# A change to a kernel

A Trainium2 kernel in Tile for eight cores. Each change is traced through the code before it is run; then its result is given, and at the end why.

## The inputs

From the reference program:

~~~python
kernel_name = 'mk_sandwich_d2_jaxref_r8_917bb6'
~~~

The reference program's inputs, by name, type and shape, before any split over the cores:

~~~text
L0_attn_x: bfloat16 [2, 1024, 256]
L0_attn_wq_codes: bfloat16 [256, 2048]
L0_attn_wq_scales: bfloat16 [8, 2048]
L0_attn_bq: bfloat16 [2048]
L0_attn_wk_codes: bfloat16 [256, 2048]
L0_attn_wk_scales: bfloat16 [8, 2048]
L0_attn_bk: bfloat16 [2048]
L0_attn_wv_codes: bfloat16 [256, 2048]
L0_attn_wv_scales: bfloat16 [8, 2048]
L0_attn_bv: bfloat16 [2048]
L0_attn_wo_codes: bfloat16 [2048, 256]
L0_attn_wo_scales: bfloat16 [64, 256]
L0_attn_bo: bfloat16 [256]
L0_ffn_gate_w: bfloat16 [704, 256]
L0_ffn_up_w: bfloat16 [704, 256]
L0_ffn_down_w: bfloat16 [256, 704]
L0_ffn_gate_s: bfloat16 [704]
L0_ffn_up_s: bfloat16 [704]
L0_ffn_down_s: bfloat16 [256]
L1_attn_w_attn: bfloat16 [256, 768]
L1_attn_b_attn: bfloat16 [768]
L1_attn_w_proj: bfloat16 [256, 256]
L1_attn_b_proj: bfloat16 [256]
L1_ffn_gate_w: bfloat16 [16, 256]
L1_ffn_Wg: bfloat16 [16, 256, 128]
L1_ffn_Wu: bfloat16 [16, 256, 128]
L1_ffn_Wd: bfloat16 [16, 128, 256]
L1_ffn_sWg: bfloat16 [256, 256]
L1_ffn_sWu: bfloat16 [256, 256]
L1_ffn_sWd: bfloat16 [256, 256]
~~~

## The kernel

This version passes the check below. Parts that the changes do not touch are left out, as marked.

~~~python
import math
from concourse import mybir
import concourse.bass as bass
AF = mybir.ActivationFunctionType
OP = mybir.AluOpType
BF = mybir.dt.bfloat16
F32 = mybir.dt.float32
I32 = mybir.dt.int32
ALL = ("core_a", "core_b", "hbm")
G8 = [list(range(8))]
EPS = 1e-5
def input_shard_spec():
    return {
        "L0_attn_wq_codes": (None, ALL), "L0_attn_wq_scales": (None, ALL), "L0_attn_bq": (ALL,),
        "L0_attn_wk_codes": (None, ALL), "L0_attn_wk_scales": (None, ALL), "L0_attn_bk": (ALL,),
        "L0_attn_wv_codes": (None, ALL), "L0_attn_wv_scales": (None, ALL), "L0_attn_bv": (ALL,),
    }
def kernel(tc, ins, outs):
    nc = tc.nc
    V, S, T, P, SY = nc.vector, nc.scalar, nc.tensor, nc.gpsimd, nc.sync
    x = ins["L0_attn_x"]
    out = outs[0]
    with tc.sbuf_pool(name="cst", bufs=1) as cst, tc.sbuf_pool(name="wk", bufs=2) as wk, \
            tc.sbuf_pool(name="sm", bufs=2) as sm, tc.psum_pool(name="ps", bufs=2) as ps:
        def psS(dt=F32, w=1024):
            return ps.tile([128, w], dt, name="psS", tag="S", bufs=2)
        def psW(shape, dt=F32):
            return ps.tile(shape, dt, name="psW", tag="W", bufs=2)
        def psA(shape, dt=F32):
            return ps.tile(shape, dt, name="psA", tag="A", bufs=1)
        def psB(shape, dt=F32):
            return ps.tile(shape, dt, name="psB", tag="B", bufs=1)
        turn = [0, True]
        def psF(shape, dt=F32):
            turn[0] += 1
            return psB(shape, dt) if turn[1] and turn[0] % 3 == 0 else psW(shape, dt)
        identb = cst.tile([128, 128], BF, name="identb")
        identf = cst.tile([128, 128], F32, name="identf")
        maskb = cst.tile([128, 128], BF, name="maskb")
        onesr = cst.tile([1, 128], BF, name="onesr")
        nhalf = cst.tile([128, 8], F32, name="nhalf")
        P.memset(nhalf[:], -0.5)
        P.memset(identb[:], 0.0)
        P.affine_select(out=identb[:], in_=identb[:], compare_op=OP.not_equal, fill=1.0, base=0,
                        pattern=[[-1, 128]], channel_multiplier=1)
        P.memset(onesr[:], 1.0)
        P.memset(maskb[:], 0.0)
        P.affine_select(out=maskb[:], in_=maskb[:], compare_op=OP.is_ge, fill=-1e30, base=0,
                        pattern=[[1, 128]], channel_multiplier=-1)
        xb = [cst.tile([128, 8, 256], BF, name=f"xb{b}") for b in range(2)]
# ... lines 51 to 54 left out
        def load_w(m):
            wc[m] = cst.tile([128, 2, 256], BF, name=f"wc{m}")
            scl[m] = cst.tile([128, 256], BF, name=f"scl{m}")
            SY.dma_start(out=wc[m][:], in_=ins[f"L0_attn_w{m}_codes"][:, :].rearrange("(p n) f -> p n f", p=128))
            SY.dma_start(out=scl[m][:], in_=ins[f"L0_attn_w{m}_scales"][:, :].unsqueeze(1).to_broadcast([8, 16, 256]))
        load_w("k")
        load_w("q")
        bqk = cst.tile([128, 2, 2], BF, name="bqk")
# ... lines 63 to 65 left out
        bvb = cst.tile([128, 256], BF, name="bvb")
# ... lines 67 to 70 left out
        bqkf = cst.tile([128, 2, 2], F32, name="bqkf")
        warm = psW([128, 512])
        wsrc = cst.tile([128, 512], BF, name="wsrc")
        P.memset(wsrc[:], 0.0)
        for _ in range(15):
            T.matmul(warm[:], identb[:], wsrc[:], start=True, stop=True)
        gT = cst.tile([128, 2, 704], BF, name="gT")
        uT = cst.tile([128, 2, 704], BF, name="uT")
        dT = cst.tile([128, 6, 256], BF, name="dT")
# ... lines 80 to 85 left out
        rgT = cst.tile([128, 2, 16], BF, name="rgT")
        SY.dma_start_transpose(out=rgT[:], in_=ins["L1_ffn_gate_w"][:, :])
        guc = cst.tile([128, 2, 6], BF, name="guc")
        dsb = cst.tile([128, 256], BF, name="dsb")
# ... lines 90 to 93 left out
        woc = cst.tile([128, 16, 256], BF, name="woc")
        wos = wk.tile([128, 16, 256], BF, name="wos", tag="Pt", bufs=5)
# ... lines 96 to 99 left out
        bor = cst.tile([1, 256], BF, name="bor")
        SY.dma_start(out=bor[:], in_=ins["L0_attn_bo"][:].unsqueeze(0))
        pid = SY.partition_id()
        xo = [cst.tile([128, 256], BF, name=f"xo{b}") for b in range(2)]
        for b in range(2):
            SY.dma_start(out=xo[b][:], in_=x[b, bass.ds(pid * 128, 128), :])
        wa = cst.tile([128, 2, 3, 32], BF, name="wa")
# ... lines 107 to 110 left out
        ba = cst.tile([64, 2], BF, name="ba")
# ... lines 112 to 115 left out
        bvl = cst.tile([128, 32], BF, name="bvl")
        SY.dma_start(out=bvl[:], in_=bav[2, bass.ds(pid * 32, 32)].partition_broadcast(128))
        wp = cst.tile([128, 2, 256], BF, name="wp")
        SY.dma_start(out=wp[:], in_=ins["L1_attn_w_proj"][:, :].rearrange("(n p) f -> p n f", p=128))
        bpr = cst.tile([1, 256], BF, name="bpr")
        SY.dma_start(out=bpr[:], in_=ins["L1_attn_b_proj"][:].unsqueeze(0))
        Wg = cst.tile([128, 18, 2, 128], BF, name="Wg")
        Wu = cst.tile([128, 18, 2, 128], BF, name="Wu")
        Wd = cst.tile([128, 18, 256], BF, name="Wd")
        for e0 in range(0, 16, 4):
# ... lines 126 to 137 left out
        waq = cst.tile([128, 2, 2, 64], BF, name="waq")
        baf = cst.tile([64, 2], F32, name="baf")
        rgTf = cst.tile([128, 2, 16], F32, name="rgTf")
        def wprep(m):
            V.tensor_tensor(w[m][:], wc[m][:], scl[m][:].unsqueeze(1).to_broadcast([128, 2, 256]), OP.mult)
        gsf = cst.tile([128, 6], F32, name="gsf")
        guf = cst.tile([128, 6], F32, name="guf")
        def prep_wo():
            for i in range(0, 16, 2):
                V.tensor_tensor(wo[:, i:i + 2, :], woc[:, i:i + 2, :], wos[:, i:i + 2, :], OP.mult)
                yield 0, 500, 450
        def prep_rest():
            P.tensor_scalar(gsf[:], guc[:, 0, :], 0.5, None, OP.mult)
            P.tensor_tensor(guf[:], gsf[:], guc[:, 1, :], OP.mult)
            yield 300
            for i in range(6):
                P.tensor_scalar(dT[:, i, :], dT[:, i, :], guf[:, i:i + 1], None, OP.mult)
                yield 900
                P.tensor_tensor(dT[:, i, :], dT[:, i, :], dsb[:], OP.mult)
                yield 625
        def prep_l1():
            P.memset(waq[:], 0.0)
            for h in range(2):
                P.tensor_copy(waq[:, :, :, 32 * h:32 * h + 16], wa[:, :, 0:2, 16 * h:16 * h + 16])
            yield 600
            P.tensor_copy(baf[:], ba[:])
            P.tensor_copy(rgTf[:], rgT[:])
            P.tensor_copy(identf[:], identb[:])
            yield 500
        rl0 = cst.tile([128, 2, 2, 8], F32, name="rl0")
        rl1 = cst.tile([128, 2, 8, 2], F32, name="rl1")
        def rstd_of(mv, n):
            ve = sm.tile([128, n], F32, name="ve", tag=f"ve{n}")
            V.tensor_scalar(ve[:], mv[:, :, 1], EPS, None, OP.add)
            rs = sm.tile([128, n], F32, name="rs", tag=f"rs{n}")
            P.tensor_tensor(rs[:], ve[:], nhalf[:, 0:n], OP.pow)
            return rs
        def ln_stats(src):
            st = sm.tile([128, 6], F32, name="st")
            V.bn_stats(st[:], src)
            mv = sm.tile([128, 1, 2], F32, name="mv")
            V.bn_aggr(mv[:, 0, :], st[:])
            return mv, rstd_of(mv, 1)
        def ln_apply(dst, src, mv, rs):
            V.tensor_scalar(dst, src, mv[:, 0, 0:1], rs[:, 0:1], OP.subtract, OP.mult)
        def a2a(dst, src, pat, stream, kind):
            with tc.collective(replica_groups=G8, shared_outs=[dst], sems=1, stream=stream) as cc:
                (recv,) = cc.sems
                inc = cc.remote_dma_broadcast_einops(dst, src, remote_sem=recv, **{kind: pat})
                cc.wait_inc(recv, inc, acquire=[dst])
        qT, kT, vA, xTs = {}, {}, {}, {}
        def l0_ln(b):
            early = b == 0
            xn = xb[b]
            st = sm.tile([128, 8, 6], F32, name="st8", bufs=2)
            mv = sm.tile([128, 8, 2], F32, name="mv8", bufs=2)
            nm = sm.tile([128, 8], F32, name="nm8", bufs=2)
            xT = wk.tile([128, 2, 1024], BF, name="xT")
            xTs[b] = xT
            rs = [None, None]
            def stats(hf):
                for i in range(hf * 4, hf * 4 + 4):
                    V.bn_stats(st[:, i, :], xb[b][:, i, :])
                for i in range(hf * 4, hf * 4 + 4):
                    V.bn_aggr(mv[:, i, :], st[:, i, :])
                rs[hf] = rstd_of(mv[:, hf * 4:hf * 4 + 4, :], 4)
            def norm(hf):
                r = rs[hf]
                if early:
                    V.scalar_tensor_tensor(nm[:, hf * 4:hf * 4 + 4], mv[:, hf * 4:hf * 4 + 4, 0], -1.0, r[:], OP.mult, OP.mult)
                for i in range(4):
                    ii = hf * 4 + i
                    if early and i >= 2:
                        S.activation(out=xn[:, ii, :], in_=xb[b][:, ii, :], func=AF.Identity,
                                     scale=r[:, i:i + 1], bias=nm[:, ii:ii + 1])
                    else:
                        V.tensor_scalar(xn[:, ii, :], xb[b][:, ii, :], mv[:, ii, 0:1], r[:, i:i + 1], OP.subtract, OP.mult)
            def trans(hf):
                pt = psF([128, 2, 512], BF)
                for i in range(4):
                    for c in range(2):
                        T.transpose(pt[:, c, i * 128:i * 128 + 128], xn[:, hf * 4 + i, :].rearrange("p (d n) -> p n d", n=2)[:, c, :], identb[:])
                if early:
                    S.copy(xT[:, 0, hf * 512:hf * 512 + 512], pt[:, 0, :])
                    V.tensor_copy(xT[:, 1, hf * 512:hf * 512 + 512], pt[:, 1, :])
                else:
                    V.tensor_copy(xT[:, :, hf * 512:hf * 512 + 512], pt[:])
            qT[b] = wk.tile([128, 2, 1024], BF, name="qT")
            kT[b] = wk.tile([128, 2, 1024], BF, name="kT")
            vA[b] = wk.tile([128, 8, 2, 130], BF, name="vA")
# ... lines 228 to 258 left out
        tail_pv = []
        def flush_pv():
            while tail_pv:
                tail_pv.pop(0)()
        def l0_qk(b, h, todo, act=()):
            for (m, hf) in todo:
                dst, j = (kT[b], 1) if m == "k" else (qT[b], 0)
                pm = psF([128, 512])
                for c in range(2):
                    T.matmul(pm[:], w[m][:, c, h * 128:h * 128 + 128], xTs[b][:, c, hf * 512:hf * 512 + 512],
                             start=c == 0, stop=c == 1)
                if (m, hf) in act:
                    S.activation(out=dst[:, h, hf * 512:hf * 512 + 512], in_=pm[:], func=AF.Identity,
                                 bias=bqkf[:, j, h:h + 1])
                else:
                    V.tensor_scalar(dst[:, h, hf * 512:hf * 512 + 512], pm[:], bqkf[:, j, h:h + 1], None, OP.add)
                flush_pv()
                yield 430, 300, 0 if (m, hf) in act else 700
        def l0_v(b):
            for i2 in range(4):
                pm = psF([128, 2, 256])
                for i in range(2):
                    for c in range(2):
                        T.matmul(pm[:, i, :], xTs[b][:, c, (i2 * 2 + i) * 128:(i2 * 2 + i) * 128 + 128], w["v"][:, c, :],
                                 start=c == 0, stop=c == 1)
                for i in range(2):
                    V.tensor_tensor(vA[b][:, i2 * 2 + i, :, 0:128], pm[:, i, :].rearrange("p (h d) -> p h d", h=2),
                                    bvb[:].rearrange("p (h d) -> p h d", h=2), OP.add)
                flush_pv()
                yield 430, 300, 700
        OT, OR, Pts = {}, {}, {}
        SC0 = 1.0 / math.sqrt(128.0)
        def l0_s(b, h, j):
            Pts[b, h, j] = wk.tile([128, 8, 512], BF, name="Pt", tag="Pt", bufs=5)
            for kk in range(4):
                s = psS()
                for i in range(2):
                    kt = kk * 2 + i
                    T.matmul(s[:, i * 512:i * 512 + 512], kT[b][:, h, kt * 128:kt * 128 + 128],
                             qT[b][:, h, j * 512:j * 512 + 512], start=True, stop=True)
                S.activation(out=Pts[b, h, j][:, kk * 2:kk * 2 + 2, :].rearrange("p a q -> p (a q)"), in_=s[:], func=AF.Exp, scale=SC0)
                yield 427, 904
        def l0_pv(b, h, j):
            if (h, j) == (0, 0):
                OT[b] = [wk.tile([128, 8, 128], BF, name=f"OT{hh}", bufs=1) for hh in range(2)]
            Pt = Pts[b, h, j]
            for q2 in range(2):
                bank = psF([128, 512])
                pa = bank[:, 0:260].rearrange("p (i d) -> p i d", i=2)
                pt = bank[:, 384:512].bitcast(BF).rearrange("p (i d) -> p i d", i=2)
                q0 = j * 4 + q2 * 2
                for i in range(2):
                    for kt in range(8):
                        T.matmul(pa[:, i, 0:129], Pt[:, kt, (q2 * 2 + i) * 128:(q2 * 2 + i) * 128 + 128], vA[b][:, kt, h, 0:129],
                                 start=kt == 0, stop=kt == 7)
                    if i == 0:
                        flush_pv()
                V.reciprocal(rl0[:, b, h, q0:q0 + 2], pa[:, :, 128])
                on = sm.tile([128, 2, 128], BF, name="on")
                V.tensor_tensor(on[:], pa[:, :, 0:128],
                                rl0[:, b, h, q0:q0 + 2].unsqueeze(2).to_broadcast([128, 2, 128]), OP.mult)
                def fin(pt=pt, on=on, q0=q0):
                    for i in range(2):
                        T.transpose(pt[:, i, :], on[:, i, :], identb[:])
                    V.tensor_copy(OT[b][h][:, q0:q0 + 2, :], pt)
                tail_pv.append(fin)
                yield 1010, 0, 620
        def l0_send(b, h):
            flush_pv()
            OR[b, h] = wk.tile([128, 8, 128], BF, name="OR", tag="OR", bufs=2)
            a2a(OR[b, h][:], OT[b][h][:], "R p S f -> S p R f", f"o{h}", "rearrange")
            yield 112, 2300
        x2, hR = {}, {}
        def res_ln(a, xin, dst):
            mv, rs = ln_stats(a)
            yield 0, 1600
            z = sm.tile([128, 256], F32, name="z")
            V.scalar_tensor_tensor(z[:], a, rs[:, 0:1], xin, OP.mult, OP.add)
            mv2, rs2 = ln_stats(z[:])
            yield 0, 2000
            ln_apply(dst, z[:], mv2, rs2)
            yield 0, 500
            return z, mv, rs
        def res_fix(xo_, z, mv, rs):
            mr = sm.tile([128, 1], F32, name="mr")
            V.tensor_tensor(mr[:], mv[:, 0, 0:1], rs[:, 0:1], OP.mult)
            V.tensor_scalar(xo_, z[:], mr[:, 0:1], None, OP.subtract)
        def l0_post(b):
            pa = psA([128, 256])
            T.matmul(pa[:], onesr[:], bor[:], start=True, stop=False)
            for hd in range(2):
                if hd == 1:
                    while ("send", b, 1) not in done:
                        yield 0, 300
                    yield 0, max(0, done[("send", b, 1)] - clk[0])
                for r in range(8):
                    T.matmul(pa[:], OR[b, hd][:, r, :], wo[:, 2 * r + hd, :], start=False, stop=hd == 1 and r == 7)
                yield 860, 150
            h = sm.tile([128, 256], BF, name="h")
            z, mv, rs = yield from res_ln(pa[:], xo[b][:], h[:])
            pt = psA([128, 2, 128], BF)
            for c in range(2):
                T.transpose(pt[:, c, :], h[:, c * 128:c * 128 + 128], identb[:])
            hT = sm.tile([128, 2, 128], BF, name="hT")
            V.tensor_copy(hT[:], pt[:])
            x1 = sm.tile([128, 256], F32, name="x1")
            yield 110, 450
            hh = sm.tile([128, 6, 128], BF, name="hh")
            for g3 in range(2):
                gu = psS()
                pg = gu[:, 0:384].rearrange("p (i t) -> p i t", i=3)
                pu = gu[:, 512:896].rearrange("p (i t) -> p i t", i=3)
                for (pp, W) in ((pg, gT), (pu, uT)):
                    for i in range(3):
                        it = g3 * 3 + i
                        i0 = it * 128 if it < 5 else 576
                        for c in range(2):
                            T.matmul(pp[:, i, :], W[:, c, i0:i0 + 128], hT[:, c, :], start=c == 0, stop=c == 1)
                th = sm.tile([128, 3, 128], BF, name="th")
                for i in range(3):
                    S.activation(out=th[:, i, :], in_=pg[:, i, :], func=AF.Tanh, scale=gsf[:, g3 * 3 + i:g3 * 3 + i + 1])
                if g3 == 0:
                    res_fix(x1[:], z, mv, rs)
                a = sm.tile([128, 3, 128], BF, name="a")
                V.scalar_tensor_tensor(a[:], th[:], 1.0, pg, OP.add, OP.mult)
                V.tensor_tensor(hh[:, g3 * 3:g3 * 3 + 3, :], pu, a[:], OP.mult)
                yield 670, 1300 if g3 else -10000, 1000, 760
            while "rest" not in done:
                yield 0, 300
            pa = psA([128, 256])
            for it in range(6):
                lo = 0 if it < 5 else 64
                T.matmul(pa[:], hh[lo:128, it, :], dT[lo:128, it, :], start=it == 0, stop=it == 5)
            yield 640, 150
            h = sm.tile([128, 256], BF, name="h")
            z, mv, rs = yield from res_ln(pa[:], x1[:], h[:])
            pt = psA([128, 2, 128], BF)
            for c in range(2):
                T.transpose(pt[:, c, :], h[:, c * 128:c * 128 + 128], identb[:])
            hT = sm.tile([128, 2, 128], BF, name="hTs")
            V.tensor_copy(hT[:], pt[:])
            x2[b] = wk.tile([128, 256], F32, name="x2")
            hR[b] = wk.tile([128, 8, 256], BF, name="hR", tag="R8", bufs=2)
            a2a(hR[b][:], hT[:].rearrange("p c t -> p (c t)"), "R p f -> S p R f", "h", "repeat")
            res_fix(x2[b][:], z, mv, rs)
            yield 110, 3300
        yR, q1, k1, v1, P1 = {}, {}, {}, {}, {}
        def l1_qkv(b):
            q = q1[b] = wk.tile([64, 1024], BF, name="q1", tag="qT")
            k = k1[b] = wk.tile([64, 1024], BF, name="k1", tag="kT")
            v = v1[b] = wk.tile([128, 8, 2, 18], BF, name="v1")
            P.memset(v[:, :, :, 16:17], 1.0)
            hv = hR[b][:].rearrange("p r (c t) -> p r c t", c=2)
            for hf in range(2):
                for (dst, j) in ((k, 1), (q, 0)):
                    pm = psW([64, 512])
                    for c in range(2):
                        T.matmul(pm[:], waq[:, c, j, :], hv[:, hf * 4:hf * 4 + 4, c, :], start=c == 0, stop=c == 1)
                    if j == 0:
                        S.activation(out=dst[:, hf * 512:hf * 512 + 512], in_=pm[:], func=AF.Identity, bias=baf[:, j:j + 1])
                    else:
                        V.tensor_scalar(dst[:, hf * 512:hf * 512 + 512], pm[:], baf[:, j:j + 1], None, OP.add)
                    yield 430, 300, 0 if j == 0 else 700
                pv = psW([128, 4, 32])
                for r in range(4):
                    for c in range(2):
                        T.matmul(pv[:, r, :], hv[:, hf * 4 + r, c, :], wa[:, c, 2, :], start=c == 0, stop=c == 1)
                V.tensor_tensor(v[:, hf * 4:hf * 4 + 4, :, 0:16], pv[:].rearrange("p r (h d) -> p r h d", h=2),
                                bvl[:].rearrange("p (h d) -> p h d", h=2).unsqueeze(1).to_broadcast([128, 4, 2, 16]), OP.add)
                yield 250, 250
        def l1_s(b, j):
            P1[b, j] = [wk.tile([128, 4, 2, 512], BF, name="P1", tag="Pt", bufs=5) for _ in range(j + 1)]
            for kt in range(4 * j + 4):
                q0 = max(0, kt * 128 - j * 512)
                wd = 512 - q0
                diag = kt >= 4 * j
                s = psS()
                for h in range(2):
                    if diag:
                        T.matmul(s[:, h * 512:h * 512 + 128], identb[:], maskb[:], start=True, stop=False)
                cuts = [(0, 128, False), (128, wd, True)] if diag else [(0, wd, True)]
                for (a0, a1, st) in cuts:
                    if a0 < a1:
                        for h in range(2):
                            T.matmul(s[:, h * 512 + a0:h * 512 + a1], k1[b][32 * h:32 * h + 16, kt * 128:kt * 128 + 128],
                                     q1[b][32 * h:32 * h + 16, j * 512 + q0 + a0:j * 512 + q0 + a1], start=st, stop=True,
                                     tile_position=(32 * h, 0))
                S.activation(out=P1[b, j][kt // 4][:, kt % 4, :, q0:512], in_=s[:].rearrange("p (h q) -> p h q", h=2)[:, :, 0:wd],
                             func=AF.Exp, scale=0.25)
                yield 100 + wd * 0.5, 70 + wd * 1.67
        yS = {}
        def l1_pv(b, j):
            if j == 0:
                yS[b] = wk.tile([128, 8, 2, 16], BF, name="y")
            pa = psW([128, 4, 2, 18])
            for q in range(4):
                qt = 4 * j + q
                for h in range(2):
                    for kt in range(qt + 1):
                        T.matmul(pa[:, q, h, 0:17], P1[b, j][kt // 4][:, kt % 4, h, q * 128:q * 128 + 128], v1[b][:, kt, h, 0:17],
                                 start=kt == 0, stop=kt == qt)
            V.reciprocal(rl1[:, b, 4 * j:4 * j + 4, :], pa[:, :, :, 16])
            V.tensor_tensor(yS[b][:, 4 * j:4 * j + 4, :, :], pa[:, :, :, 0:16],
                            rl1[:, b, 4 * j:4 * j + 4, :].unsqueeze(3).to_broadcast([128, 4, 2, 16]), OP.mult)
            if j == 1:
                yR[b] = wk.tile([128, 8, 32], BF, name="yR")
                a2a(yR[b][:], yS[b][:].rearrange("p s h d -> p s (h d)"), "R p S f -> S p R f", "y", "rearrange")
            yield (1600 if j else 700), (2300 if j else 0)
        def l1_post(b):
# ... lines 468 to 474 left out
            yT = sm.tile([128, 2, 128], BF, name="yT")
# ... lines 476 to 481 left out
            x3 = sm.tile([128, 256], F32, name="x3")
            h = sm.tile([128, 256], F32, name="hf", bufs=1)
# ... lines 484 to 488 left out
            hT = sm.tile([128, 2, 128], BF, name="hTm")
            V.tensor_copy(hT[:], pt[:])
            hTf = sm.tile([128, 2, 128], F32, name="hTf")
            S.copy(hTf[:], pt[:])
            yield 500, 450
            hh = sm.tile([128, 18, 128], BF, name="hm", bufs=2)
            def group(e0):
                n = 2 if e0 == 16 else 4
                gu = psS()
                pg = gu[:, 0:n * 128].rearrange("p (e t) -> p e t", e=n)
                pu = gu[:, 512:512 + n * 128].rearrange("p (e t) -> p e t", e=n)
                for (pp, W) in ((pg, Wg), (pu, Wu)):
                    for i in range(n):
                        for c in range(2):
                            T.matmul(pp[:, i, :], W[:, e0 + i, c, :], hT[:, c, :], start=c == 0, stop=c == 1)
                a = sm.tile([128, 4, 128], BF, name="am")
                if last:
                    S.activation(out=a[:, 0:n, :], in_=pg, func=AF.Silu)
                    uc = sm.tile([128, 4, 128], BF, name="thm")
                    S.copy(uc[:, 0:n, :], pu)
                    V.tensor_tensor(hh[:, e0:e0 + n, :], uc[:, 0:n, :], a[:, 0:n, :], OP.mult)
                else:
                    th = sm.tile([128, 4, 128], BF, name="thm")
                    S.activation(out=th[:, 0:n, :], in_=pg, func=AF.Tanh, scale=0.5)
                    V.scalar_tensor_tensor(a[:, 0:n, :], th[:, 0:n, :], 1.0, pg, OP.add, OP.mult)
                    V.tensor_tensor(hh[:, e0:e0 + n, :], pu, a[:, 0:n, :], OP.mult)
            pr = bank([128, 16])
            for c in range(2):
                T.matmul(pr[:], hTf[:, c, :], rgTf[:, c, :], start=c == 0, stop=c == 1)
            sg = sm.tile([128, 16], F32, name="sg")
            S.activation(out=sg[:], in_=pr[:], func=AF.Tanh, scale=0.5)
            group(0)
            res_fix(x3[:], z, mv, rs)
            yield 1100, 300, 1400, 1080
            V.tensor_scalar(sg[:], sg[:], 1.0, 0.5, OP.add, OP.mult)
            m8 = sm.tile([128, 8], F32, name="m8")
            V.max(m8[:], sg[:])
            rp = sm.tile([128, 16], F32, name="rp")
            V.match_replace(rp[:], m8[:], sg[:], 0.0)
            ck = sm.tile([128, 16], F32, name="ck")
            V.tensor_tensor(ck[:], sg[:], rp[:], OP.subtract)
            den = sm.tile([128, 1], F32, name="den")
            V.tensor_reduce(den[:], m8[:], mybir.AxisListType.X, OP.add)
            V.tensor_scalar(den[:], den[:], 1e-6, None, OP.add)
            rd = sm.tile([128, 1], F32, name="rd")
            V.reciprocal(rd[:], den[:])
            cb = sm.tile([128, 16], F32, name="cb")
            V.tensor_scalar(cb[:], ck[:], rd[:, 0:1], 2.5 if last else 1.25, OP.mult, OP.mult)
            group(4)
            yield 900, 900, 2500, 1000
            pt = bank([16, 128])
            T.transpose(pt[:], cb[:], identf[:])
            cT = sm.tile([16, 128], BF, name="cT")
            V.tensor_copy(cT[:], pt[:])
            group(8)
            yield 1000, 300, 1200, 1000
            cB = sm.tile([128, 16, 128], BF, name="cB", bufs=1)
            for e4 in range(4):
                pc = psW([128, 4, 128])
                for i in range(4):
                    T.matmul(pc[:, i, :], identb[0:16, e4 * 4 + i:e4 * 4 + i + 1].to_broadcast([16, 128]), cT[:], start=True, stop=True)
                if e4 % 2:
                    S.copy(cB[:, e4 * 4:e4 * 4 + 4, :], pc[:])
                else:
                    V.tensor_copy(cB[:, e4 * 4:e4 * 4 + 4, :], pc[:])
                if e4 % 2:
                    flush_pv()
                    yield 460, 300, 600
            group(12)
            yield 900, 300, 1200, 1000
            for e0 in (0, 4):
                V.tensor_tensor(hh[:, e0:e0 + 4, :], hh[:, e0:e0 + 4, :], cB[:, e0:e0 + 4, :], OP.mult)
            group(16)
            if not last:
                V.tensor_scalar(hh[:, 16:18, :], hh[:, 16:18, :], 0.5, None, OP.mult)
            yield 450, 300, 1200, 600
            for e0 in (8, 12):
                V.tensor_tensor(hh[:, e0:e0 + 4, :], hh[:, e0:e0 + 4, :], cB[:, e0:e0 + 4, :], OP.mult)
            yield 0, 100, 600
            pa = bank([128, 256])
            order = list(range(8)) + [16, 17] + list(range(8, 16))
            for j, e in enumerate(order):
                T.matmul(pa[:], hh[:, e, :], Wd[:, e, :], start=j == 0, stop=j == 17)
                if j == 9:
                    yield 1000, 0
            yield 900, 150
            mv, rs = ln_stats(pa[:])
            yield 0, 1500
            t = sm.tile([128, 256], F32, name="t")
            ln_apply(t[:], pa[:], mv, rs)
            xf = wk.tile([128, 256], BF, name="xf")
            V.tensor_tensor(xf[:], t[:], x3[:], OP.add)
            xR = wk.tile([128, 8, 256], BF, name="xR", tag="R8", bufs=2)
            a2a(xR[:], xf[:], "R p f -> S p R f", "x", "repeat")
            SY.dma_start(out=out[b, :, :].rearrange("(r p) f -> p r f", p=128), in_=xR[:])
            yield 0, 0
        def silu_table():
            d = sm.tile([128, 1], F32, name="dsilu")
            S.activation(out=d[:], in_=nhalf[:, 0:1], func=AF.Silu)
            yield 0, 0
        E = mybir.EngineType
        KQ = [("k", 0), ("q", 0), ("k", 1), ("q", 1)]
        AQ = (("q", 0), ("q", 1), ("k", 1))
        SLOW = 1.23
        queues = {
            "A": [("ln1", [], lambda: l0_ln(1)), ("post0", [("send", 0, 0), "wo"], lambda: l0_post(0)),
                  ("post1", [("send", 1, 0)], lambda: l0_post(1))],
            "W": [("wo", ["pv000"], prep_wo)],
            "B": [("l1post0", ["l1pv01"], lambda: l1_post(0))],
            "C": [("silu", ["l1s11"], silu_table), ("l1post1", ["l1pv11"], lambda: l1_post(1))],
            "main": [("s000", [], lambda: l0_s(0, 0, 0)), ("s001", ["q00"], lambda: l0_s(0, 0, 1)),
                     ("s010", ["k01", "q01"], lambda: l0_s(0, 1, 0)), ("s011", ["q01b"], lambda: l0_s(0, 1, 1)),
                     ("s100", ["qk10k", "q10"], lambda: l0_s(1, 0, 0)), ("s101", ["q10b"], lambda: l0_s(1, 0, 1)),
                     ("s110", ["k11", "q11"], lambda: l0_s(1, 1, 0)), ("s111", ["q11b"], lambda: l0_s(1, 1, 1))],
            "main2": [("l1s00", ["l1qkv0"], lambda: l1_s(0, 0)), ("l1s01", [], lambda: l1_s(0, 1)),
                      ("l1s10", ["l1qkv1"], lambda: l1_s(1, 0)), ("l1s11", [], lambda: l1_s(1, 1))],
            "fill": [("q00", [], lambda: l0_qk(0, 0, KQ[3:], AQ)), ("k01", [], lambda: l0_qk(0, 1, KQ[0:3:2], AQ)),
                     ("q01", [], lambda: l0_qk(0, 1, KQ[1:2], AQ)),
                     ("v0", [], lambda: l0_v(0)), ("q01b", [], lambda: l0_qk(0, 1, KQ[3:], AQ)),
                     ("pv000", ["s000", "v0"], lambda: l0_pv(0, 0, 0)),
                     ("pv001", ["s001"], lambda: l0_pv(0, 0, 1)), (("send", 0, 0), ["pv001"], lambda: l0_send(0, 0)),
                     ("pv010", ["s010"], lambda: l0_pv(0, 1, 0)),
                     ("qk10k", ["ln1"], lambda: l0_qk(1, 0, KQ[0:3:2], AQ)),
                     ("pv011", ["s011"], lambda: l0_pv(0, 1, 1)), (("send", 0, 1), ["pv011"], lambda: l0_send(0, 1)),
                     ("q10", ["ln1"], lambda: l0_qk(1, 0, KQ[1:2], AQ)),
                     ("q10b", ["ln1"], lambda: l0_qk(1, 0, KQ[3:], AQ)),
                     ("k11", [], lambda: l0_qk(1, 1, KQ[0:3:2], AQ)), ("q11", [], lambda: l0_qk(1, 1, KQ[1:2], AQ)),
                     ("v1", [], lambda: l0_v(1)),
                     ("pv100", ["s100", "v1"], lambda: l0_pv(1, 0, 0)), ("q11b", [], lambda: l0_qk(1, 1, KQ[3:], AQ)),
                     ("pv101", ["s101"], lambda: l0_pv(1, 0, 1)), (("send", 1, 0), ["pv101"], lambda: l0_send(1, 0)),
                     ("pv110", ["s110"], lambda: l0_pv(1, 1, 0)),
                     ("pv111", ["s111"], lambda: l0_pv(1, 1, 1)), (("send", 1, 1), ["pv111"], lambda: l0_send(1, 1)),
                     ("l1qkv0", ["post0"], lambda: l1_qkv(0)), ("l1pv00", ["l1s00"], lambda: l1_pv(0, 0)),
                     ("l1pv01", ["l1s01"], lambda: l1_pv(0, 1)), ("l1qkv1", ["post1"], lambda: l1_qkv(1)),
                     ("l1pv10", ["l1s10"], lambda: l1_pv(1, 0)), ("l1pv11", ["l1s11"], lambda: l1_pv(1, 1))],
            "prep": [("rest", ["ln1"], prep_rest), ("l1w", [], prep_l1)],
        }
        tiles = {"s" + k: ("pv" + k, 1) for k in ("000", "001", "010", "011", "100", "101", "110", "111")}
        tiles.update({"l1s" + k: ("l1pv" + k, 1 + int(k[1])) for k in ("00", "01", "10", "11")})
        taken = ["wo"]
        done = {}
        clk = [0.0]
        live = {}
        dve = [0.0]
        act = [0.0, 0.0]
        def ready_at(q, k=0):
            if k >= len(queues[q]):
                return None
            name, deps, make = queues[q][k]
            if name in live:
                return live[name][1]
            if any(d not in done for d in deps):
                return None
            if name in tiles:
                for i in range(len(taken) - 5, len(taken) - 5 + tiles[name][1]):
                    if i >= 0 and taken[i] not in done:
                        return None
            return max([0.0] + [done[d] for d in deps])
        def emit(q, k=0):
            name, deps, make = queues[q][k]
            if name not in live:
                live[name] = [make(), 0.0]
                if name in tiles:
                    taken.extend([tiles[name][0]] * tiles[name][1])
            try:
                r = next(live[name][0])
            except StopIteration:
                done[name] = live[name][1]
                queues[q].pop(k)
                return
            if q == "prep":
                live[name][1] = max(live[name][1], clk[0]) + r
                return
            cost, lat = r[0], r[1]
            print("EM", int(clk[0]), q, name, r, "dve", int(dve[0]), "act", int(act[0]))
            if len(r) > 2:
                dve[0] = max(dve[0], clk[0] + cost * SLOW) + r[2]
            if len(r) > 3:
                end = max(act[1], clk[0] + cost * SLOW + 250) + r[3]
                act[0], act[1] = act[1], end
                lat += max(0, end - clk[0] - cost * SLOW)
            if q in ("main", "main2"):
                start = max(clk[0], act[0])
                clk[0] = start + cost * SLOW
                end = max(clk[0] + 250, act[1]) + lat
                act[0], act[1] = act[1], end
                live[name][1] = 0.0
            else:
                clk[0] += cost * SLOW
                live[name][1] = clk[0] + lat
        with tc.manual_schedule(engines={E.PE, E.Activation, E.DVE, E.Pool}):
            for _ in l0_ln(0):
# ... lines 681 to 684 left out
            while any(queues.values()):
                now = clk[0]
                cand = []
                late = "A" if "post0" in done and "post1" not in done else ""
                pr = ready_at("prep")
                if pr is not None and pr <= now:
                    emit("prep")
                    continue
                for (q, p) in (("A", 0), ("C", 0.5), ("W", 0.7), ("B", 1.5)):
                    t = ready_at(q)
                    if t is not None:
                        cand.append((max(t, dve[0] - 1200) if q == "W" else t, p, q, 0))
                for (q, p) in (("main", 1), ("main2", 1.2)):
                    t = ready_at(q)
                    if t is not None:
                        cand.append((max(t, act[0], act[1] - 300 if q == "main2" and "A" in late else 0), p, q, 0))
                for k in range(3):
                    t = ready_at("fill", k)
                    if t is not None:
                        cand.append((max(t, dve[0] - 1800), 2 + k, "fill", k))
                ok = [c for c in cand if c[0] <= now]
                if ok:
                    c = min(ok, key=lambda c: c[1])
                    emit(c[2], c[3])
                    continue
                nxt = [c[0] for c in cand] + ([pr] if pr is not None else [])
                assert nxt, (queues, list(done))
                gap = min(nxt) - clk[0]
                if gap > 600 and "s001" in done:
                    d = psW([128, 512])
                    for _ in range(int(gap * 0.6 / 270)):
                        T.matmul(d[:], identb[:], wsrc[:], start=True, stop=True)
                clk[0] = min(nxt)
        assert not queues["fill"]
~~~

## The check

Each version is built for the chip and then run in the instruction-level simulator with its race detector on. The run must end, and the outputs must be finite and agree with the reference within bounds. A version can fail by a data race, a semaphore race, a deadlock, NaN or inf, wrong values, a read of memory that it has not written, or a refusal by the build. The simulator fills memory that was never written with NaN and refuses most reads of bytes that still belong to an earlier tile. Tile gives a tile its slot at its first write; tiles of one tag take their slots in the order in which the code first writes them, while other ready work may be reordered; a deadlock over slots is found when the kernel is built. The race detector takes semaphore waits and drains, with what follows from them, as order. Queue order serves between TensorE's matmuls and transposes, except in the row-tile case below; on another engine it does not order a compute instruction's write after an earlier compute instruction's read, whatever the distance. It also counts as data races, when nothing orders them, two engines on one PSUM bank and 32-partition quadrant, reads included; two matmuls from different row tiles of one tiling mode into one bank and quadrant; and two Pool instructions in which different Q7 cores both read or both write the same 16 partitions, the cores being counted from each operand's start partition. A wait on an engine's compute instruction covers its earlier compute instructions. Most reads of SBUF or PSUM bytes last written under another tensor's name are refused, padding included.

## Change 1, to the kernel above

~~~diff
--- before.py
+++ after.py
@@ -26,8 +26,18 @@
             return ps.tile([128, w], dt, name="psS", tag="S", bufs=2)
         def psW(shape, dt=F32):
             return ps.tile(shape, dt, name="psW", tag="W", bufs=2)
+        bankA = ps.tile([128, 512], F32, name="psA", tag="A", bufs=1)
+        scratch = bankA[:, 256:512]
         def psA(shape, dt=F32):
-            return ps.tile(shape, dt, name="psA", tag="A", bufs=1)
+            v = bankA[0:shape[0], 0:256]
+            if dt != F32:
+                v = v.bitcast(dt)
+            v = v[:, 0:math.prod(shape[1:])]
+            if len(shape) == 3:
+                v = v.rearrange("p (a b) -> p a b", a=shape[1])
+            elif len(shape) == 4:
+                v = v.rearrange("p (a b c) -> p a b c", a=shape[1], b=shape[2])
+            return v
         def psB(shape, dt=F32):
             return ps.tile(shape, dt, name="psB", tag="B", bufs=1)
         turn = [0, True]
@@ -322,7 +332,7 @@
                         T.transpose(pt[:, i, :], on[:, i, :], identb[:])
                     V.tensor_copy(OT[b][h][:, q0:q0 + 2, :], pt)
                 tail_pv.append(fin)
-                yield 1010, 0, 620
+                yield 1010, 800 * q2, 620
         def l0_send(b, h):
             flush_pv()
             OR[b, h] = wk.tile([128, 8, 128], BF, name="OR", tag="OR", bufs=2)
@@ -382,7 +392,7 @@
                 a = sm.tile([128, 3, 128], BF, name="a")
                 V.scalar_tensor_tensor(a[:], th[:], 1.0, pg, OP.add, OP.mult)
                 V.tensor_tensor(hh[:, g3 * 3:g3 * 3 + 3, :], pu, a[:], OP.mult)
-                yield 670, 1300 if g3 else -10000, 1000, 760
+                yield 670, 1300 if g3 else -1, 1000, 760
             while "rest" not in done:
                 yield 0, 300
             pa = psA([128, 256])
@@ -403,29 +413,30 @@
             res_fix(x2[b][:], z, mv, rs)
             yield 110, 3300
         yR, q1, k1, v1, P1 = {}, {}, {}, {}, {}
-        def l1_qkv(b):
-            q = q1[b] = wk.tile([64, 1024], BF, name="q1", tag="qT")
-            k = k1[b] = wk.tile([64, 1024], BF, name="k1", tag="kT")
-            v = v1[b] = wk.tile([128, 8, 2, 18], BF, name="v1")
-            P.memset(v[:, :, :, 16:17], 1.0)
+        def l1_qkv(b, hf):
+            if hf == 0:
+                q = q1[b] = wk.tile([64, 1024], BF, name="q1", tag="qT")
+                k = k1[b] = wk.tile([64, 1024], BF, name="k1", tag="kT")
+                v = v1[b] = wk.tile([128, 8, 2, 18], BF, name="v1")
+                P.memset(v[:, :, :, 16:17], 1.0)
+            q, k, v = q1[b], k1[b], v1[b]
             hv = hR[b][:].rearrange("p r (c t) -> p r c t", c=2)
-            for hf in range(2):
-                for (dst, j) in ((k, 1), (q, 0)):
-                    pm = psW([64, 512])
-                    for c in range(2):
-                        T.matmul(pm[:], waq[:, c, j, :], hv[:, hf * 4:hf * 4 + 4, c, :], start=c == 0, stop=c == 1)
-                    if j == 0:
-                        S.activation(out=dst[:, hf * 512:hf * 512 + 512], in_=pm[:], func=AF.Identity, bias=baf[:, j:j + 1])
-                    else:
-                        V.tensor_scalar(dst[:, hf * 512:hf * 512 + 512], pm[:], baf[:, j:j + 1], None, OP.add)
-                    yield 430, 300, 0 if j == 0 else 700
-                pv = psW([128, 4, 32])
-                for r in range(4):
-                    for c in range(2):
-                        T.matmul(pv[:, r, :], hv[:, hf * 4 + r, c, :], wa[:, c, 2, :], start=c == 0, stop=c == 1)
-                V.tensor_tensor(v[:, hf * 4:hf * 4 + 4, :, 0:16], pv[:].rearrange("p r (h d) -> p r h d", h=2),
-                                bvl[:].rearrange("p (h d) -> p h d", h=2).unsqueeze(1).to_broadcast([128, 4, 2, 16]), OP.add)
-                yield 250, 250
+            for (dst, j) in ((k, 1), (q, 0)):
+                pm = psW([64, 512])
+                for c in range(2):
+                    T.matmul(pm[:], waq[:, c, j, :], hv[:, hf * 4:hf * 4 + 4, c, :], start=c == 0, stop=c == 1)
+                if j == 0:
+                    S.activation(out=dst[:, hf * 512:hf * 512 + 512], in_=pm[:], func=AF.Identity, bias=baf[:, j:j + 1])
+                else:
+                    V.tensor_scalar(dst[:, hf * 512:hf * 512 + 512], pm[:], baf[:, j:j + 1], None, OP.add)
+                yield 430, 300, 0 if j == 0 else 700
+            pv = psW([128, 4, 32])
+            for r in range(4):
+                for c in range(2):
+                    T.matmul(pv[:, r, :], hv[:, hf * 4 + r, c, :], wa[:, c, 2, :], start=c == 0, stop=c == 1)
+            V.tensor_tensor(v[:, hf * 4:hf * 4 + 4, :, 0:16], pv[:].rearrange("p r (h d) -> p r h d", h=2),
+                            bvl[:].rearrange("p (h d) -> p h d", h=2).unsqueeze(1).to_broadcast([128, 4, 2, 16]), OP.add)
+            yield 250, 250
         def l1_s(b, j):
             P1[b, j] = [wk.tile([128, 4, 2, 512], BF, name="P1", tag="Pt", bufs=5) for _ in range(j + 1)]
             for kt in range(4 * j + 4):
@@ -519,7 +530,7 @@
             S.activation(out=sg[:], in_=pr[:], func=AF.Tanh, scale=0.5)
             group(0)
             res_fix(x3[:], z, mv, rs)
-            yield 1100, 300, 1400, 1080
+            yield 1100, -1, 1400, 1080
             V.tensor_scalar(sg[:], sg[:], 1.0, 0.5, OP.add, OP.mult)
             m8 = sm.tile([128, 8], F32, name="m8")
             V.max(m8[:], sg[:])
@@ -535,15 +546,15 @@
             cb = sm.tile([128, 16], F32, name="cb")
             V.tensor_scalar(cb[:], ck[:], rd[:, 0:1], 2.5 if last else 1.25, OP.mult, OP.mult)
             group(4)
-            yield 900, 900, 2500, 1000
+            yield 900, -1, 2500, 1000
+            group(8)
             pt = bank([16, 128])
             T.transpose(pt[:], cb[:], identf[:])
             cT = sm.tile([16, 128], BF, name="cT")
             V.tensor_copy(cT[:], pt[:])
-            group(8)
-            yield 1000, 300, 1200, 1000
+            yield 1100, -1, 800, 1000
             cB = sm.tile([128, 16, 128], BF, name="cB", bufs=1)
-            for e4 in range(4):
+            def bcast(e4):
                 pc = psW([128, 4, 128])
                 for i in range(4):
                     T.matmul(pc[:, i, :], identb[0:16, e4 * 4 + i:e4 * 4 + i + 1].to_broadcast([16, 128]), cT[:], start=True, stop=True)
@@ -551,33 +562,40 @@
                     S.copy(cB[:, e4 * 4:e4 * 4 + 4, :], pc[:])
                 else:
                     V.tensor_copy(cB[:, e4 * 4:e4 * 4 + 4, :], pc[:])
-                if e4 % 2:
-                    flush_pv()
-                    yield 460, 300, 600
+                flush_pv()
+            def weigh(e0):
+                V.tensor_tensor(hh[:, e0:e0 + 4, :], hh[:, e0:e0 + 4, :], cB[:, e0:e0 + 4, :], OP.mult)
             group(12)
-            yield 900, 300, 1200, 1000
-            for e0 in (0, 4):
-                V.tensor_tensor(hh[:, e0:e0 + 4, :], hh[:, e0:e0 + 4, :], cB[:, e0:e0 + 4, :], OP.mult)
+            yield 900, 0, 400, 1000
+            bcast(0)
+            bcast(1)
+            yield 460, -1, 600
             group(16)
             if not last:
                 V.tensor_scalar(hh[:, 16:18, :], hh[:, 16:18, :], 0.5, None, OP.mult)
-            yield 450, 300, 1200, 600
-            for e0 in (8, 12):
-                V.tensor_tensor(hh[:, e0:e0 + 4, :], hh[:, e0:e0 + 4, :], cB[:, e0:e0 + 4, :], OP.mult)
-            yield 0, 100, 600
+            yield 450, 0, 400, 500
+            weigh(0)
+            bcast(2)
+            bcast(3)
+            yield 460, 300, 1000
+            weigh(4)
             pa = bank([128, 256])
-            order = list(range(8)) + [16, 17] + list(range(8, 16))
+            order = [16, 17] + list(range(16))
             for j, e in enumerate(order):
                 T.matmul(pa[:], hh[:, e, :], Wd[:, e, :], start=j == 0, stop=j == 17)
+                if j == 5:
+                    weigh(8)
+                    yield 640, 0, 300
                 if j == 9:
-                    yield 1000, 0
-            yield 900, 150
+                    weigh(12)
+                    yield 430, 0, 300
+            yield 860, 150
             mv, rs = ln_stats(pa[:])
+            u = sm.tile([128, 256], F32, name="t")
+            V.tensor_scalar(u[:], pa[:], mv[:, 0, 0:1], None, OP.subtract)
             yield 0, 1500
-            t = sm.tile([128, 256], F32, name="t")
-            ln_apply(t[:], pa[:], mv, rs)
             xf = wk.tile([128, 256], BF, name="xf")
-            V.tensor_tensor(xf[:], t[:], x3[:], OP.add)
+            V.scalar_tensor_tensor(xf[:], u[:], rs[:, 0:1], x3[:], OP.mult, OP.add)
             xR = wk.tile([128, 8, 256], BF, name="xR", tag="R8", bufs=2)
             a2a(xR[:], xf[:], "R p f -> S p R f", "x", "repeat")
             SY.dma_start(out=out[b, :, :].rearrange("(r p) f -> p r f", p=128), in_=xR[:])
@@ -600,8 +618,8 @@
                      ("s010", ["k01", "q01"], lambda: l0_s(0, 1, 0)), ("s011", ["q01b"], lambda: l0_s(0, 1, 1)),
                      ("s100", ["qk10k", "q10"], lambda: l0_s(1, 0, 0)), ("s101", ["q10b"], lambda: l0_s(1, 0, 1)),
                      ("s110", ["k11", "q11"], lambda: l0_s(1, 1, 0)), ("s111", ["q11b"], lambda: l0_s(1, 1, 1))],
-            "main2": [("l1s00", ["l1qkv0"], lambda: l1_s(0, 0)), ("l1s01", [], lambda: l1_s(0, 1)),
-                      ("l1s10", ["l1qkv1"], lambda: l1_s(1, 0)), ("l1s11", [], lambda: l1_s(1, 1))],
+            "main2": [("l1s00", ["l1qkv0a"], lambda: l1_s(0, 0)), ("l1s01", ["l1qkv0b"], lambda: l1_s(0, 1)),
+                      ("l1s10", ["l1qkv1a"], lambda: l1_s(1, 0)), ("l1s11", ["l1qkv1b"], lambda: l1_s(1, 1))],
             "fill": [("q00", [], lambda: l0_qk(0, 0, KQ[3:], AQ)), ("k01", [], lambda: l0_qk(0, 1, KQ[0:3:2], AQ)),
                      ("q01", [], lambda: l0_qk(0, 1, KQ[1:2], AQ)),
                      ("v0", [], lambda: l0_v(0)), ("q01b", [], lambda: l0_qk(0, 1, KQ[3:], AQ)),
@@ -618,8 +636,8 @@
                      ("pv101", ["s101"], lambda: l0_pv(1, 0, 1)), (("send", 1, 0), ["pv101"], lambda: l0_send(1, 0)),
                      ("pv110", ["s110"], lambda: l0_pv(1, 1, 0)),
                      ("pv111", ["s111"], lambda: l0_pv(1, 1, 1)), (("send", 1, 1), ["pv111"], lambda: l0_send(1, 1)),
-                     ("l1qkv0", ["post0"], lambda: l1_qkv(0)), ("l1pv00", ["l1s00"], lambda: l1_pv(0, 0)),
-                     ("l1pv01", ["l1s01"], lambda: l1_pv(0, 1)), ("l1qkv1", ["post1"], lambda: l1_qkv(1)),
+                     ("l1qkv0a", ["post0"], lambda: l1_qkv(0, 0)), ("l1qkv0b", ["post0"], lambda: l1_qkv(0, 1)), ("l1pv00", ["l1s00"], lambda: l1_pv(0, 0)),
+                     ("l1pv01", ["l1s01"], lambda: l1_pv(0, 1)), ("l1qkv1a", ["post1"], lambda: l1_qkv(1, 0)), ("l1qkv1b", ["post1"], lambda: l1_qkv(1, 1)),
                      ("l1pv10", ["l1s10"], lambda: l1_pv(1, 0)), ("l1pv11", ["l1s11"], lambda: l1_pv(1, 1))],
             "prep": [("rest", ["ln1"], prep_rest), ("l1w", [], prep_l1)],
         }
@@ -644,10 +662,16 @@
                     if i >= 0 and taken[i] not in done:
                         return None
             return max([0.0] + [done[d] for d in deps])
+        heat = []
+        def warm_up(n):
+            for _ in range(n):
+                T.matmul(scratch, identb[:], wsrc[:, 0:256], start=True, stop=True)
+            heat.append((clk[0], 256 * n))
+            clk[0] += 131 * n
         def emit(q, k=0):
             name, deps, make = queues[q][k]
             if name not in live:
-                live[name] = [make(), 0.0]
+                live[name] = [make(), 0.0, False]
                 if name in tiles:
                     taken.extend([tiles[name][0]] * tiles[name][1])
             try:
@@ -661,12 +685,21 @@
                 return
             cost, lat = r[0], r[1]
             print("EM", int(clk[0]), q, name, r, "dve", int(dve[0]), "act", int(act[0]))
+            live[name][2] = r[1] == -1
             if len(r) > 2:
                 dve[0] = max(dve[0], clk[0] + cost * SLOW) + r[2]
             if len(r) > 3:
                 end = max(act[1], clk[0] + cost * SLOW + 250) + r[3]
                 act[0], act[1] = act[1], end
-                lat += max(0, end - clk[0] - cost * SLOW)
+                lat = act[0] - clk[0] - cost * SLOW if lat == -1 else lat + max(0, end - clk[0] - cost * SLOW)
+            elif lat == -1:
+                lat = act[0] - clk[0] - cost * SLOW
+            if "s111" in done and cost:
+                have = sum(c for (t, c) in heat if t > clk[0] - 3400)
+                if have < 3500:
+                    n = min(3, int((3500 - have) / 256) + 1)
+                    warm_up(n)
+            heat.append((clk[0], cost * 2.4 * (0.1 if q == "main2" else 0.25 if "l1pv" in str(name) else 1)))
             if q in ("main", "main2"):
                 start = max(clk[0], act[0])
                 clk[0] = start + cost * SLOW
@@ -690,8 +723,11 @@
                 if pr is not None and pr <= now:
                     emit("prep")
                     continue
+                hold = "l1qkv1a" in done and "l1s11" not in done
                 for (q, p) in (("A", 0), ("C", 0.5), ("W", 0.7), ("B", 1.5)):
                     t = ready_at(q)
+                    if q == "B" and hold and t is not None and "l1post0" in live and live["l1post0"][2]:
+                        continue
                     if t is not None:
                         cand.append((max(t, dve[0] - 1200) if q == "W" else t, p, q, 0))
                 for (q, p) in (("main", 1), ("main2", 1.2)):
@@ -710,9 +746,9 @@
                 nxt = [c[0] for c in cand] + ([pr] if pr is not None else [])
                 assert nxt, (queues, list(done))
                 gap = min(nxt) - clk[0]
-                if gap > 600 and "s001" in done:
-                    d = psW([128, 512])
-                    for _ in range(int(gap * 0.6 / 270)):
-                        T.matmul(d[:], identb[:], wsrc[:], start=True, stop=True)
+                if gap > 300 and "s001" in done:
+                    t = clk[0]
+                    warm_up(int(gap * 0.6 / 135))
+                    clk[0] = t
                 clk[0] = min(nxt)
         assert not queues["fill"]
~~~

### Trace

1. Hunks, in order.
 - `bankA` replaces the per-call tag "A" tiles. `psA` becomes a view of columns 0:256, and `scratch` is columns 256:512 of the same [128,512] fp32 tile.
 - `l0_pv`, `l0_post` and `l1_post` yields change (latencies, and a -1 marker).
 - `l1_qkv` is split by `hf`, with tags qT, kT and v1.
 - `l1_post` is reordered: `bcast`, `weigh`, order `[16, 17] + 0..15`, two yields inside the `pa` group, and `u` with a fused last add.
 - The queues depend on l1qkv0a/0b/1a/1b.
 - `warm_up`, `heat` and the -1 handling are added in `emit`. `hold` is added for B. Gap filling goes to `scratch` instead of a psW tile.

2. PSUM space. S is 2 tiles × 4 KiB = 4 banks, W is 2, A is 1 and B is 1, so 8 banks as before. `bankA` is 512 × 4 = 2048 bytes, exactly one bank.

3. `psA` views. [128,256] F32 gives 256 columns. [128,2,128] BF bitcasts 256 fp32 to 512 bf16, takes the first 256 and rearranges with a=2. [16,128] and [128,16] fit. No view reaches columns 256:512. All are one tensor name, so alternating fp32 and bf16 contents does not cross names, and each use writes before it reads.

4. Does anything order a `scratch` matmul against VectorE or ScalarE reads of `psA`? Both are in one tile, and same-bank pairs of two engines within a tensor are serialised automatically. Matmuls are mutually ordered on the queue. No bank conflict follows.

5. `l1_qkv(b, 1)` reads `q1[b]`; could it be emitted before hf 0? Both entries become ready at `done["post0"]`, and priority is `2 + k`, so the smaller index starts first. The tiles and the `P.memset` are emitted with hf 0's first piece. `l1_s(b, 0)` touches kt 0..3 and q 0..511, all hf 0. `l1_s(b, 1)` depends on the b half. `l1_pv(0, 0)` reads v kt 0..3, also hf 0.

6. `l1_post` reordering. `weigh(0)` and `weigh(4)` follow `bcast(0)` and `bcast(1)`. `weigh(8)` and `weigh(12)` follow `bcast(2)` and `bcast(3)`. The product takes e = 16, 17, 0..3 by j = 5, 4..7 by j = 9, then 8..15. `weigh(4)` precedes j = 0, `weigh(8)` is emitted at j = 5 and `weigh(12)` at j = 9. Every expert is weighted before use. `(pa - mean) * rs + x3` equals the old expression. `u` keeps name "t" and its shape.

7. `hold` can skip B only while "l1s11" is outstanding. That chain needs l1qkv1b and P1 slots freed by `l1pv` entries, none of which needs l1post0. No scheduling cycle appears.

8. `warm_up` issues `T.matmul(scratch, ..., start=True, stop=True)`. The Trainium skill's PSUM page says a first matmul clears the written-bits over the whole 2 KiB bank on every quadrant it writes, whichever bytes it covers. `scratch` spans 128 partitions of the bank that holds every `psA` accumulation, so columns 0:256 lose their bits too. The old filler wrote a separate `psW` tile and could not do this. Question: can a `warm_up` fall inside an open `psA` group?

9. `l0_post` holds a group open across yields: `T.matmul(pa[:], onesr[:], bor[:], start=True, stop=False)`, eight matmuls for hd 0, `yield 860, 150`, then `while ("send", b, 1) not in done: yield 0, 300`, and eight more with `start=False`. Between the two halves the scheduler emits other work.

10. Gap route first. While A polls, its candidate is at most `clk + 300`, and the test is `gap > 300`. Adding 300 to the clock rounds exactly except at a power-of-two crossing, so the gap is 300 and no filler is issued there. This route is closed during the polling.

11. Emit route: `if "s111" in done and cost:` with `have < 3500`. For post0 the group normally opens and closes well before s111. For post1, hd 0 can run once send(1,0) lands, while hd 1 needs send(1,1), which needs pv111, which needs s111. So the tail of the wait always has "s111" in `done`, and every emitted piece with nonzero cost is tested.

12. Rough numbers, with T as the end of s101. Send(1,0) completes near T+5700 at the earliest and hd 0 opens the group after that. s111 ends near T+7400. The two pv111 pieces are stamped near T+7400 and T+8650, each worth 1010 × 2.4 = 2424. The last one's 800 latency puts send(1,1) near T+10700, and its 2300 puts hd 1 near T+13000.

13. In that stretch the fill and main2 queues run l1qkv0a/b and then l1s00 and l1s01, once post0 is done. Main2 pieces count only a tenth: a 356-cost piece adds about 85. The first pv111 stamp leaves the 3400 window near T+10800 and the second near T+12050. Each qkv half adds about 2660, but only briefly. The total therefore tends to fall below 3500 before hd 1, and the next piece emits up to three `scratch` matmuls.

14. Does any line test for an open group? `warm_up` has no such guard, and neither the `s111` test nor the heat test looks at A. Consequence on the chip: hd 1's first `start=False` matmul finds cleared bits and overwrites. The bias and the eight hd 0 products are lost for batch 1, and the remaining seven matmuls add to that half sum. The layer norm and all of batch 1 follow from a wrong row. On the chip the values stay finite, and no wait is violated.

15. `l1_post` also holds `pa` open at j = 5 and j = 9 with costs 640 and 430. `bank` is bound in lines left out, so this is not used. Alone, the recent pieces, with the heat of the gap filler, likely keep `have` above 3500 there.

16. Weighing. Space, views, split and expert order close. The one fault met is a bank-wide bit clear during post1's open accumulation. It depends on the schedule model's heat, so it is likely rather than certain. If no `warm_up` lands in that window, the version should pass. The forecast is finite wrong values in batch 1.

Verdict before the run: it gives wrong values (chance of passing: 27 in 100).

### Result

The version deadlocked.

~~~text
concourse.bass_interp.DeadlockException: Deadlock detected!
Tile mv_2051 (needed by I-2052, InstBNStatsAggregate from kernel.py::189) is waiting for a slot of tag 'mv' (without tag= or offset=, a tile's tag is its name) of pool 'sm' (bufs=2); all of that tag's slots are held by mv_2020, mv_2043.
If the tiles on a line above must be live at the same time, raise bufs= for their tag or give some of them another tag.
Core 0, ins I-2054, InstTensorScalarPtr from kernel.py::181 deadlocked waiting for instruction I-2052, InstBNStatsAggregate from kernel.py::189 to complete in instruction I-2054
Core 0, ins I-2056, InstTensorTensor from kernel.py::183 deadlocked waiting for instruction I-2054, InstTensorScalarPtr from kernel.py::181 to complete in instruction I-2056
Core 0, ins I-2058, InstTensorScalarPtr from kernel.py::595 deadlocked waiting for instruction I-2052, InstBNStatsAggregate from kernel.py::189 to complete in instruction I-2058
Core 0, ins I-2058, InstTensorScalarPtr from kernel.py::595 deadlocked waiting for instruction I-2054, InstTensorScalarPtr from kernel.py::181 to start in instruction I-2058
Core 0, ins I-2066, InstTensorScalarPtr from kernel.py::598 deadlocked waiting for instruction I-2056, InstTensorTensor from kernel.py::183 to complete in instruction I-2066
Core 0, ins I-2066, InstTensorScalarPtr from kernel.py::598 deadlocked waiting for instruction I-2058, InstTensorScalarPtr from kernel.py::595 to complete in instruction I-2066
Core 0, ins I-2069, InstRemoteDMABroadcastHostgenTriggerAnt from kernel.py::194 deadlocked waiting for instruction I-2056, InstTensorTensor from kernel.py::183 to start in instruction I-2069
Core 0, ins I-2070, InstRegisterAlu from kernel.py::194 deadlocked waiting for instruction I-2069, InstRemoteDMABroadcastHostgenTriggerAnt from kernel.py::194 to start in instruction I-2070
[cut]
~~~

## Trying a fix

No step of the trace counts these slots. Tag `mv` has two, held by mv_2020 and mv_2043; `bn_aggr` I-2052 (line 189) needs mv_2051. I-2058 (line 595) is the new `u` subtraction, so mv_2051 belongs to an `l1_post` tail. The holders are likely one `res_ln` of another chain: its `mv` lives until `res_fix`, its `mv2` until `ln_apply`, beyond a yield. In manual order that `ln_apply` stands behind I-2052 on VectorE, so no slot is freed. The changed latencies, yields and `hold` let these pieces interleave. Queue dependencies allow two such chains at once (A with B, or B with C), each with at most two live statistics: four slots. `rs` from `rstd_of` lives as long under tag `rs1`, also two slots, and would block next. Giving both tags four slots keeps the new schedule.

~~~diff
--- before.py
+++ after.py
@@ -180,5 +180,5 @@
             ve = sm.tile([128, n], F32, name="ve", tag=f"ve{n}")
             V.tensor_scalar(ve[:], mv[:, :, 1], EPS, None, OP.add)
-            rs = sm.tile([128, n], F32, name="rs", tag=f"rs{n}")
+            rs = sm.tile([128, n], F32, name="rs", tag=f"rs{n}", bufs=4)
             P.tensor_tensor(rs[:], ve[:], nhalf[:, 0:n], OP.pow)
             return rs
@@ -186,5 +186,5 @@
             st = sm.tile([128, 6], F32, name="st")
             V.bn_stats(st[:], src)
-            mv = sm.tile([128, 1, 2], F32, name="mv")
+            mv = sm.tile([128, 1, 2], F32, name="mv", bufs=4)
             V.bn_aggr(mv[:, 0, :], st[:])
             return mv, rstd_of(mv, 1)
~~~

Four slots cover two interleaved chains, so I-2052 and the following `rs` write find free ones. The added tiles hold 4 to 16 bytes per partition before padding, a small space risk. `ve`, `st` and `z` stay within two. The larger risk was hidden by the deadlock: `warm_up` with `start=True` on `scratch` can clear the written-bits of an open `psA` group, which on the chip would give wrong finite values in batch 1. Chance of passing: 46 in 100.

The patched version passed the check.

The run confirms that four slots each for `mv` and `rs` end the deadlock and that the feared bit clear did no harm in this order; the patched version was not run on a chip. It cures the fault and gives up only some SBUF. Keeping the chains apart in the queues should also mend it, but was not tried. The `rs` hunk was not tested alone, so "would block next" is unproven. That hunk also gives tag `rs4` four slots. The two-per-chain count guesses at left-out lines of `l1_post`, and the messages do not say which chain wrote the two `mv` tiles that hold the slots.

## Why change 1 failed

The deciding rule comes from the message and the code: a tile waits for a slot until a release, and under `manual_schedule` with `E.DVE` listed VectorE work appears to keep its emission order. A release that needs a later VectorE instruction therefore never comes.

The kernel before the change had the same two slots and no `hold`, and it passed, so its emission order kept the chains apart enough.

On a chip. The build stops while the instructions are being ordered, so no program exists and nothing reaches a chip.

The trace in hindsight. Step 7 went wrong. It asked only whether the generator queues could cycle ("No scheduling cycle appears") and never counted tiles of pool "sm". Step 6 checked `u` for name and shape but not what was live around it.

Steps 8 to 14 forecast a bit clear by `warm_up` in post1's open group. The rule cited is sound and no guard is printed. But the patched version keeps `warm_up` and `l0_post` as they were, and `clk`, `heat` and the queues do not read `bufs`, so it should emit the same order. It passed a simulator that follows the written-bits, so no damaging clear landed in that order. Steps 12 and 13 were estimates given too much weight. Step 16 summed up space from PSUM alone, and its "If no `warm_up` lands in that window, the version should pass" was false: the two `mv` slots stop the build wherever `warm_up` lands.

To carry over. When a change moves pieces of one generator chain so that they can fall between those of another under a fixed engine order, count the tiles of each shared tag that stay live across yields against `bufs`, including small statistics tiles.
